# A change to a kernel

A Trainium2 kernel in Tile for eight cores. Each change is traced through the code before it is run; then its result is given, and at the end why.

## The inputs

From the reference program:

~~~python
kernel_name = 'mk_recurrent_d1_jaxref_r8_c8ed87'
~~~

The reference program's inputs, by name, type and shape, before any split over the cores:

~~~text
L0_attn_x: bfloat16 [1, 1024, 512]
L0_attn_wq: bfloat16 [512, 512]
L0_attn_bq: bfloat16 [512]
L0_attn_wk: bfloat16 [512, 128]
L0_attn_bk: bfloat16 [128]
L0_attn_wv: bfloat16 [512, 128]
L0_attn_bv: bfloat16 [128]
L0_ffn_W: bfloat16 [512, 512]
L0_ffn_b: bfloat16 [512]
L0_ffn_A: bfloat16 [8, 512, 16]
L0_ffn_B: bfloat16 [8, 16, 512]
L0_ffn_p_scores: bfloat16 [8]
~~~

## The kernel

This version passes the check below.

~~~python
import numpy as np
import concourse.bass as bass
from concourse import mybir
from concourse.replica_groups import get_cc_xor_peer_info
F32, BF, FH = mybir.dt.float32, mybir.dt.bfloat16, mybir.dt.float16
ALU = mybir.AluOpType
ACTF = mybir.ActivationFunctionType
AX = mybir.AxisListType
SHIFT = 45.0
def input_shard_spec():
    return {}
def rope_tables():
    inv = 1.0 / 10000.0 ** (np.arange(0, 16, 2, dtype=np.float32) / 16)
    ang = np.arange(1024, dtype=np.float32)[None, :] * inv[:, None]
    c8, s8 = np.cos(ang), np.sin(ang)
    c16, s16 = np.concatenate([c8, c8]), np.concatenate([-s8, s8])
    cos = np.tile(c16, (8, 1))
    sin = np.tile(s16, (8, 1))
    qt = np.tile(np.concatenate([c16, s16]), (4, 1))
    both = np.stack([cos, sin, qt], 1).astype(np.float16)
    return both
def kernel(tc, ins, outs):
    nc = tc.nc
    ins = {k: v[tuple([slice(None)] * len(v.shape))] for k, v in ins.items()}
    x = ins["L0_attn_x"][0]
    out = outs[0][0]
    wq, bq, wk, bk, wv, bv = (ins["L0_attn_" + n] for n in ("wq", "bq", "wk", "bk", "wv", "bv"))
    W, b, A, Bm, ps = (ins["L0_ffn_" + n] for n in ("W", "b", "A", "B", "p_scores"))
    tabs = rope_tables()
    tab_d = nc.inline_tensor(np.ascontiguousarray(np.concatenate([tabs, tabs], 2)), name="ropetab")
    id_d = nc.inline_tensor(np.eye(128, dtype=np.float16), name="idh")
    id32_d = nc.inline_tensor(np.eye(128, dtype=np.float32), name="idf")
    pid = nc.sync.partition_id()
    import contextlib
    with contextlib.ExitStack() as es:
        cst = es.enter_context(tc.sbuf_pool(name="cst", bufs=1))
        wrk = es.enter_context(tc.sbuf_pool(name="wrk", bufs=3))
        pp = es.enter_context(tc.sbuf_pool(name="pp", bufs=4))
        psS = es.enter_context(tc.psum_pool(name="psS", bufs=2))
        psA = es.enter_context(tc.psum_pool(name="psA", bufs=1))
        psW = es.enter_context(tc.psum_pool(name="psW", bufs=2))
        nc.scalar.preload_act_table_set("natural_log_exp_and_others")
        xs = [cst.tile([128, 512], BF, name=f"x{j}") for j in range(8)]
        tab = cst.tile([128, 3, 1024], FH, name="tab")
        for j in range(8):
            off = nc.sync.snap(((pid + j) % 8) * 128)
            nc.sync.dma_start(out=xs[j][:], in_=x[bass.ds(off, 128), :])
            if j == 1:
                o = nc.sync.snap(pid * 128)
                for t in range(3):
                    nc.sync.dma_start(out=tab[:, t, :], in_=tab_d[:, t, bass.ds(o, 1024)])
        idh = cst.tile([128, 128], FH, name="idh")
        idf = cst.tile([128, 128], F32, name="idf")
        nc.scalar.dma_start(out=idh[:], in_=id_d[:, :])
        wk_r = cst.tile([128, 5, 128], BF, name="wk_r")
        wv_r = cst.tile([128, 5, 128], BF, name="wv_r")
        wq_r = cst.tile([128, 5, 512], BF, name="wq_r")
        nc.gpsimd.memset(wk_r[:, 4, :], 0.0)
        nc.gpsimd.memset(wq_r[:, 4, :], 0.0)
        nc.gpsimd.memset(wv_r[:, 4, :], 0.0)
        bz = cst.tile([128, 512], BF, name="bz")
        nc.gpsimd.memset(bz[:], 0.0)
        ones = cst.tile([128, 128], FH, name="ones")
        nc.gpsimd.memset(ones[:], 1.0)
        nc.scalar.dma_start(out=wk_r[:, 0:4, :], in_=wk.rearrange("(c p) n -> p c n", p=128))
        nc.scalar.dma_start(out=wk_r[0:1, 4, :], in_=bk.unsqueeze(0))
        nc.scalar.dma_start(out=wq_r[:, 0:4, :], in_=wq.rearrange("(c p) n -> p c n", p=128))
        nc.scalar.dma_start(out=wq_r[0:1, 4, :], in_=bq.unsqueeze(0))
        nc.scalar.dma_start(out=wv_r[:, 0:4, :], in_=wv.rearrange("(c p) n -> p c n", p=128))
        nc.scalar.dma_start(out=wv_r[0:1, 4, :], in_=bv.unsqueeze(0))
        nc.gpsimd.dma_start(out=idf[:], in_=id32_d[:, :])
        nc.gpsimd.dma_start(out=bz[0:1, :], in_=b.unsqueeze(0))
        A_r = cst.tile([128, 4, 8, 16], BF, name="A_r")
        for c in range(4):
            nc.gpsimd.dma_start(out=A_r[:, c], in_=A[:, c * 128:(c + 1) * 128, :].rearrange("e p r -> p e r"))
        B_r = cst.tile([128, 512], BF, name="B_r")
        nc.gpsimd.dma_start(out=B_r[:], in_=Bm.rearrange("e r o -> (e r) o"))
        p_c = cst.tile([128, 1], BF, name="p_c")
        nc.gpsimd.dma_start(out=p_c[:], in_=ps.unsqueeze(1).broadcast_to([8, 16]).unsqueeze(2))
        W_r = cst.tile([128, 4, 512], BF, name="W_r")
        nc.gpsimd.dma_start(out=W_r[:], in_=W.rearrange("(c p) n -> p c n", p=128))
        wk1 = cst.tile([128, 5, 2, 4, 2, 16], BF, name="wk1")
        wk2 = cst.tile([128, 5, 2, 4, 2, 16], BF, name="wk2")
        kin = wk_r[:].rearrange("p c (g d) -> p (c g) d", d=16)
        k1 = wk1[:].rearrange("p c f j u d -> p (c f j) u d")
        k2 = wk2[:].rearrange("p c f j u d -> p (c f j) u d")
        for u in range(2):
            nc.vector.tensor_copy(out=k1[:, :, u, :], in_=kin)
            for h in range(2):
                nc.vector.tensor_copy(out=k2[:, :, u, h * 8:h * 8 + 8], in_=kin[:, :, 8 - h * 8:16 - h * 8])
        wqx = cst.tile([128, 5, 2, 4, 4, 32], BF, name="wqx")
        for r in range(4):
            qin = wq_r[:].rearrange("p c (f j r d) -> p (c f) j r d", d=16, r=4, j=4)[:, :, :, r, :]
            qx = wqx[:].rearrange("p c f r j e -> p (c f) r j e")[:, :, r]
            nc.vector.tensor_copy(out=qx[:, :, :, 0:16], in_=qin)
            for h in range(2):
                nc.vector.tensor_copy(out=qx[:, :, :, 16 + h * 8:24 + h * 8], in_=qin[:, :, :, 8 - h * 8:16 - h * 8])
        khat = cst.tile([128, 2, 1024], FH, name="khat")
        vaug = cst.tile([128, 8, 8, 32], BF, name="vaug")
        nc.gpsimd.memset(vaug[:], 0.0)
        nc.gpsimd.memset(vaug[:, :, :, 16:17], 1.0)
        xnT = [cst.tile([128, 4, 128], FH, name=f"xnT{j}") for j in range(8)]
        qh = cst.tile([128, 2, 4, 128], FH, name="qh")
        def chunk(j):
            st = wrk.tile([128, 6], F32, name="st")
            nc.vector.bn_stats(out=st[:], in_=xs[j][:])
            mv = wrk.tile([128, 2], F32, name="mv")
            nc.vector.bn_aggr(out=mv[:], in_=st[:])
            ve = wrk.tile([128, 1], F32, name="ve")
            nc.vector.tensor_scalar(out=ve[:], in0=mv[:, 1:2], scalar1=1e-5, scalar2=None, op0=ALU.add)
            lv = wrk.tile([128, 1], F32, name="lv")
            nc.scalar.activation(out=lv[:], in_=ve[:], func=ACTF.Ln)
            rs = wrk.tile([128, 1], F32, name="rs")
            nc.scalar.activation(out=rs[:], in_=lv[:], func=ACTF.Exp, scale=-0.5)
            xn = wrk.tile([128, 512], FH, name="xn")
            eng = nc.vector if j < 2 else nc.gpsimd
            nc.vector.tensor_scalar(out=xn[:], in0=xs[j][:], scalar1=mv[:, 0:1], scalar2=rs[:],
                                    op0=ALU.subtract, op1=ALU.mult)
            tp = psW.tile([128, 4, 128], FH, name="tp", tag="w")
            for c in range(4):
                nc.tensor.transpose(tp[:, c, :], xn[:, c * 128:(c + 1) * 128], idh[:])
            nc.vector.tensor_copy(out=xnT[j][:], in_=tp[:])
            kp = psW.tile([128, 2, 2, 128], F32, name="kp", tag="w")
            for v, wx in ((0, wk1), (1, wk2)):
                for f in range(2):
                    for c in range(5):
                        nc.tensor.matmul(kp[:, v, f, :], lhsT=wx[:, c, f].rearrange("p j u d -> p (j u d)"),
                                         rhs=xnT[j][:, c, :] if c < 4 else ones[:], start=c == 0, stop=c == 4)
            t1 = wrk.tile([128, 2, 128], FH, name="t1")
            t2 = wrk.tile([128, 2, 128], FH, name="t2")
            for v, t in ((0, t1), (1, t2)):
                nc.vector.tensor_tensor(out=t[:], in0=kp[:, v], op=ALU.mult,
                                        in1=tab[:, v, j * 128:(j + 1) * 128].unsqueeze(1).broadcast_to([128, 2, 128]))
            nc.gpsimd.tensor_tensor(out=khat[:, :, j * 128:(j + 1) * 128], in0=t1[:], in1=t2[:], op=ALU.add)
            vp = psW.tile([128, 128], F32, name="vp", tag="w")
            for c in range(5):
                nc.tensor.matmul(vp[:], lhsT=xnT[j][:, c, :] if c < 4 else ones[:], rhs=wv_r[:, c, :],
                                 start=c == 0, stop=c == 4)
            nc.vector.tensor_copy(out=vaug[:, j, :, 0:16], in_=vp[:].rearrange("p (g d) -> p g d", d=16))
        def qproj():
            for f in range(2):
                qp = psW.tile([128, 4, 128], F32, name="qp", tag="w")
                for r in range(4):
                    for c in range(5):
                        nc.tensor.matmul(qp[:, r, :], lhsT=wqx[:, c, f, r].rearrange("p j e -> p (j e)"),
                                         rhs=xnT[0][:, c, :] if c < 4 else ones[:], start=c == 0, stop=c == 4)
                nc.vector.tensor_tensor(out=qh[:, f], in0=qp[:], op=ALU.mult,
                                        in1=tab[:, 2, 0:128].unsqueeze(1).broadcast_to([128, 4, 128]))
        acc = [psA.tile([128, 4, 128], F32, name=f"acc{f}") for f in range(2)]
        cnt = {}
        def attn(j, f):
            for jj in range(2):
                S = psS.tile([128, 2, 512], F32, name="S")
                P = pp.tile([128, 2, 512], BF, name="P")
                for u in range(2):
                    g = jj * 2 + u
                    nc.tensor.matmul(S[:, u, :], lhsT=khat[32 * g:32 * g + 32, f, j * 128:(j + 1) * 128],
                                     rhs=qh[32 * g:32 * g + 32, f].rearrange("p r q -> p (r q)"),
                                     start=True, stop=True, tile_position=(32 * g, 0))
                nc.scalar.activation(out=P[:], in_=S[:], func=ACTF.Exp, scale=0.25, bias=nbias[:])
                for u in range(2):
                    g = jj * 2 + u
                    n = cnt.get((f, g), 0)
                    cnt[(f, g)] = n + 1
                    nc.tensor.matmul(acc[f][32 * g:32 * g + 32].rearrange("p r q -> p (r q)"),
                                     lhsT=vaug[:, j, f * 4 + g, :], rhs=P[:, u, :],
                                     start=n == 0, stop=n == 7, tile_position=(0, 32 * g))
        nbias = cst.tile([128, 1], F32, name="nbias")
        nc.vector.memset(nbias[:], -SHIFT)
        g_t = cst.tile([128, 512], F32, name="g_t")
        def ffn():
            WT = cst.tile([128, 4, 512], BF, name="WT")
            idb = cst.tile([128, 128], BF, name="idb")
            nc.vector.tensor_copy(out=idb[:], in_=idh[:])
            for c in range(4):
                wp = psW.tile([128, 512], BF, name="wp", tag="w")
                for o in range(4):
                    nc.tensor.transpose(wp[:, o * 128:(o + 1) * 128], W_r[:, o, c * 128:(c + 1) * 128], idb[:])
                nc.vector.tensor_copy(out=WT[:, c, :], in_=wp[:])
            zp = psW.tile([128, 512], F32, name="zp", tag="w")
            for c in range(5):
                nc.tensor.matmul(zp[:], lhsT=xnT[0][:, c, :] if c < 4 else ones[:],
                                 rhs=WT[:, c, :] if c < 4 else bz[:], start=c == 0, stop=c == 4)
            z = cst.tile([128, 512], F32, name="z")
            nc.vector.tensor_copy(out=z[:], in_=zp[:])
            up = psW.tile([128, 128], F32, name="up", tag="w")
            for c in range(4):
                nc.tensor.matmul(up[:], lhsT=A_r[:, c].rearrange("p e r -> p (e r)"), rhs=xnT[0][:, c, :],
                                 start=c == 0, stop=c == 3)
            uT = cst.tile([128, 128], FH, name="uT")
            nc.vector.tensor_scalar(out=uT[:], in0=up[:], scalar1=p_c[:], scalar2=None, op0=ALU.mult)
            mp = psW.tile([128, 512], F32, name="mp", tag="w")
            nc.tensor.matmul(mp[:], lhsT=uT[:], rhs=B_r[:], start=True, stop=True)
            m = cst.tile([128, 512], F32, name="m")
            nc.vector.tensor_copy(out=m[:], in_=mp[:])
            n2 = cst.tile([128, 2], F32, name="n2")
            junk = cst.tile([128, 512], F32, name="junk")
            junk2 = cst.tile([128, 512], F32, name="junk2")
            nc.vector.scalar_tensor_tensor(out=junk[:], in0=z[:], scalar=1.0, in1=z[:], op0=ALU.mult, op1=ALU.mult,
                                           accum_out=n2[:, 0:1])
            nc.vector.scalar_tensor_tensor(out=junk2[:], in0=m[:], scalar=1.0, in1=m[:], op0=ALU.mult, op1=ALU.mult,
                                           accum_out=n2[:, 1:2])
            nc.vector.tensor_scalar(out=n2[:], in0=n2[:], scalar1=1e-18, scalar2=None, op0=ALU.max)
            ln = cst.tile([128, 2], F32, name="ln")
            nc.scalar.activation(out=ln[:], in_=n2[:], func=ACTF.Ln)
            nr = cst.tile([128, 2], F32, name="nr")
            nc.scalar.activation(out=nr[:], in_=ln[:], func=ACTF.Exp, scale=0.5)
            gm = cst.tile([128, 1], F32, name="gm")
            nc.vector.tensor_scalar(out=gm[:], in0=nr[:, 1:2], scalar1=1e-6, scalar2=None, op0=ALU.add)
            nc.vector.reciprocal(out=gm[:], in_=gm[:])
            nc.vector.scalar_tensor_tensor(out=gm[:], in0=gm[:], scalar=0.5, in1=nr[:, 0:1], op0=ALU.mult, op1=ALU.mult)
            nc.vector.tensor_scalar(out=gm[:], in0=gm[:], scalar1=1.0, scalar2=None, op0=ALU.min)
            h = cst.tile([128, 512], F32, name="h")
            nc.vector.scalar_tensor_tensor(out=h[:], in0=m[:], scalar=gm[:], in1=z[:], op0=ALU.mult, op1=ALU.add)
            e = cst.tile([128, 512], F32, name="e")
            nc.scalar.activation(out=e[:], in_=h[:], func=ACTF.Exp, scale=-1.0)
            nc.vector.tensor_scalar(out=e[:], in0=e[:], scalar1=1.0, scalar2=None, op0=ALU.add)
            nc.vector.reciprocal(out=e[:], in_=e[:])
            nc.vector.tensor_tensor(out=g_t[:], in0=h[:], in1=e[:], op=ALU.mult)
        ob = [cst.tile([128, 256], BF, name=f"ob{f}") for f in range(2)]
        def fin(f):
            ac = cst.tile([128, 4, 128], F32, name=f"ac{f}")
            nc.vector.tensor_copy(out=ac[:], in_=acc[f][:])
            T = psW.tile([128, 4, 4, 32], F32, name="T", tag="w")
            for r in range(4):
                nc.tensor.transpose(T[:, r].rearrange("q j e -> q (j e)"), ac[:, r, :], idf[:])
            rc = cst.tile([128, 4, 4], F32, name=f"rc{f}")
            nc.vector.reciprocal(out=rc[:].unsqueeze(3), in_=T[:, :, :, 16:17])
            s = cst.tile([128, 4, 4, 16], F32, name=f"s{f}")
            nc.vector.tensor_tensor(out=s[:], in0=T[:, :, :, 0:16].rearrange("q r j d -> q j r d"),
                                    in1=rc[:].rearrange("q r j -> q j r").unsqueeze(3).broadcast_to([128, 4, 4, 16]), op=ALU.mult)
            s2 = s[:].rearrange("q j r d -> q (j r d)")
            nc.vector.tensor_tensor(out=s2, in0=s2, in1=g_t[:, f * 256:(f + 1) * 256], op=ALU.mult)
            nc.vector.tensor_tensor(out=ob[f][:], in0=s2, in1=xs[0][:, f * 256:(f + 1) * 256], op=ALU.add)
        rcv = [cst.tile([128, 7, 256], BF, name=f"rcv{f}") for f in range(2)]
        for f in range(2):
            nc.gpsimd.memset(rcv[f][:], 0.0)
        def gather(f, tcc):
            for arm in tc.SwitchCoreId([mybir.EngineType.Pool], n=128):
                rank = arm.logical % 8
                if rank == 0:
                    tcc.wait_entry_barrier(synchronizes=[rcv[f][:]])
                    n = 0
                    for r in range(1, 8):
                        n += mask(arm.logical - rank + r, r).peer_dma_mask.bit_count()
                    tcc.wait_inc(tcc.sems[f], n, acquire=[rcv[f][:]])
                else:
                    p = mask(arm.logical, rank)
                    tcc.remote_dma(rcv[f][:, rank - 1, :], ob[f][:], remote_sem=tcc.sems[f], pid=p.peer_pid,
                                   routing_id=p.peer_routing_id, dma_engine_mask=p.peer_dma_mask)
            nc.sync.dma_start(out=out[0:128, f * 256:(f + 1) * 256], in_=ob[f][:])
            nc.sync.dma_start(out=out[128:1024, f * 256:(f + 1) * 256].rearrange("(s p) c -> p s c", p=128),
                              in_=rcv[f][:])
        def mask(logical, rank):
            return get_cc_xor_peer_info(logical, rank)
        chunk(0)
        qproj()
        for j in range(8):
            if j + 1 < 8:
                chunk(j + 1)
            attn(j, 0)
            attn(j, 1)
            if j == 2:
                ffn()
        fin(0)
        fin(1)
        with tc.collective(replica_groups=[list(range(8))], shared_outs=[r[:] for r in rcv], sems=2) as tcc:
            gather(0, tcc)
            gather(1, tcc)
~~~

## The check

Each version is built for the chip and then run in the instruction-level simulator with its race detector on. The run must end, and the outputs must be finite and agree with the reference within bounds. A version can fail by a data race, a semaphore race, a deadlock, NaN or inf, wrong values, a read of memory that it has not written, or a refusal by the build. The simulator fills memory that was never written with NaN and refuses most reads of bytes that still belong to an earlier tile. Tile gives a tile its slot at its first write; tiles of one tag take their slots in the order in which the code first writes them, while other ready work may be reordered; a deadlock over slots is found when the kernel is built. The race detector takes semaphore waits and drains, with what follows from them, as order. Queue order serves between TensorE's matmuls and transposes, except in the row-tile case below; on another engine it does not order a compute instruction's write after an earlier compute instruction's read, whatever the distance. It also counts as data races, when nothing orders them, two engines on one PSUM bank and 32-partition quadrant, reads included; two matmuls from different row tiles of one tiling mode into one bank and quadrant; and two Pool instructions in which different Q7 cores both read or both write the same 16 partitions, the cores being counted from each operand's start partition. A wait on an engine's compute instruction covers its earlier compute instructions. Most reads of SBUF or PSUM bytes last written under another tensor's name are refused, padding included.

## Change 1, to the kernel above

~~~diff
--- before.py
+++ after.py
@@ -1,3 +1,4 @@
+import contextlib
 import numpy as np
 import concourse.bass as bass
 from concourse import mybir
@@ -5,7 +6,7 @@
 F32, BF, FH = mybir.dt.float32, mybir.dt.bfloat16, mybir.dt.float16
 ALU = mybir.AluOpType
 ACTF = mybir.ActivationFunctionType
-AX = mybir.AxisListType
+ET = mybir.EngineType
 SHIFT = 45.0
 def input_shard_spec():
     return {}
@@ -13,12 +14,8 @@
     inv = 1.0 / 10000.0 ** (np.arange(0, 16, 2, dtype=np.float32) / 16)
     ang = np.arange(1024, dtype=np.float32)[None, :] * inv[:, None]
     c8, s8 = np.cos(ang), np.sin(ang)
-    c16, s16 = np.concatenate([c8, c8]), np.concatenate([-s8, s8])
-    cos = np.tile(c16, (8, 1))
-    sin = np.tile(s16, (8, 1))
-    qt = np.tile(np.concatenate([c16, s16]), (4, 1))
-    both = np.stack([cos, sin, qt], 1).astype(np.float16)
-    return both
+    cs = np.concatenate([c8, c8, -s8, s8]).astype(np.float16)
+    return np.tile(cs, (4, 1)), np.ascontiguousarray(cs.T)
 def kernel(tc, ins, outs):
     nc = tc.nc
     ins = {k: v[tuple([slice(None)] * len(v.shape))] for k, v in ins.items()}
@@ -26,244 +23,358 @@
     out = outs[0][0]
     wq, bq, wk, bk, wv, bv = (ins["L0_attn_" + n] for n in ("wq", "bq", "wk", "bk", "wv", "bv"))
     W, b, A, Bm, ps = (ins["L0_ffn_" + n] for n in ("W", "b", "A", "B", "p_scores"))
-    tabs = rope_tables()
-    tab_d = nc.inline_tensor(np.ascontiguousarray(np.concatenate([tabs, tabs], 2)), name="ropetab")
+    ktab_np, qtab_np = rope_tables()
+    ktab_d = nc.inline_tensor(ktab_np, name="ktab")
+    qtab_d = nc.inline_tensor(qtab_np, name="qtab")
     id_d = nc.inline_tensor(np.eye(128, dtype=np.float16), name="idh")
     id32_d = nc.inline_tensor(np.eye(128, dtype=np.float32), name="idf")
-    pid = nc.sync.partition_id()
-    import contextlib
     with contextlib.ExitStack() as es:
         cst = es.enter_context(tc.sbuf_pool(name="cst", bufs=1))
         wrk = es.enter_context(tc.sbuf_pool(name="wrk", bufs=3))
-        pp = es.enter_context(tc.sbuf_pool(name="pp", bufs=4))
+        pp = es.enter_context(tc.sbuf_pool(name="pp", bufs=5))
         psS = es.enter_context(tc.psum_pool(name="psS", bufs=2))
         psA = es.enter_context(tc.psum_pool(name="psA", bufs=1))
         psW = es.enter_context(tc.psum_pool(name="psW", bufs=2))
+        es.enter_context(tc.manual_schedule(engines={ET.PE, ET.Activation, ET.DVE, ET.Pool, ET.SP}))
+        def sb(shape, dt, name):
+            return cst.tile(shape, dt, name=name)
+        xs = [sb([128, 512], BF, f"x{j}") for j in range(8)]
+        ktab = sb([128, 1024], FH, "ktab_s")
+        qtab = sb([128, 32], FH, "qtab_s")
+        idh = sb([128, 128], FH, "idh_s")
+        idf = sb([128, 128], F32, "idf_s")
+        wk_r = sb([128, 4, 128], BF, "wk_r")
+        wv_r = sb([128, 4, 128], BF, "wv_r")
+        wq_r = sb([128, 4, 512], BF, "wq_r")
+        bqb = sb([1, 2, 512], BF, "bqb")
+        bkr = sb([1, 128], BF, "bkr")
+        bvb = sb([128, 128], BF, "bvb")
+        W_r = sb([128, 4, 512], BF, "W_r")
+        A_r = sb([128, 4, 8, 16], BF, "A_r")
+        B_r = sb([128, 512], BF, "B_r")
+        p_c = sb([128, 1], BF, "p_c")
+        nc.scalar.dma_start(out=wk_r[:], in_=wk.rearrange("(c p) n -> p c n", p=128))
+        wq_v = wq.rearrange("(c p) n -> p c n", p=128)
+        nc.scalar.dma_start(out=wq_r[:], in_=wq_v)
         nc.scalar.preload_act_table_set("natural_log_exp_and_others")
-        xs = [cst.tile([128, 512], BF, name=f"x{j}") for j in range(8)]
-        tab = cst.tile([128, 3, 1024], FH, name="tab")
-        for j in range(8):
-            off = nc.sync.snap(((pid + j) % 8) * 128)
-            nc.sync.dma_start(out=xs[j][:], in_=x[bass.ds(off, 128), :])
-            if j == 1:
-                o = nc.sync.snap(pid * 128)
-                for t in range(3):
-                    nc.sync.dma_start(out=tab[:, t, :], in_=tab_d[:, t, bass.ds(o, 1024)])
-        idh = cst.tile([128, 128], FH, name="idh")
-        idf = cst.tile([128, 128], F32, name="idf")
-        nc.scalar.dma_start(out=idh[:], in_=id_d[:, :])
-        wk_r = cst.tile([128, 5, 128], BF, name="wk_r")
-        wv_r = cst.tile([128, 5, 128], BF, name="wv_r")
-        wq_r = cst.tile([128, 5, 512], BF, name="wq_r")
-        nc.gpsimd.memset(wk_r[:, 4, :], 0.0)
-        nc.gpsimd.memset(wq_r[:, 4, :], 0.0)
-        nc.gpsimd.memset(wv_r[:, 4, :], 0.0)
-        bz = cst.tile([128, 512], BF, name="bz")
-        nc.gpsimd.memset(bz[:], 0.0)
-        ones = cst.tile([128, 128], FH, name="ones")
+        for arm in tc.SwitchCoreId([ET.SP], n=128):
+            rank = arm.logical % 8
+            def lx(j):
+                g = (rank + j) % 8
+                nc.sync.dma_start(out=xs[j][:], in_=x[g * 128:(g + 1) * 128, :])
+            o = rank * 128
+            lx(0)
+            nc.sync.dma_start(out=idh[:], in_=id_d[:, :])
+            nc.sync.dma_start(out=qtab[:], in_=qtab_d[o:o + 128, :])
+            nc.sync.dma_start(out=ktab[:, 0:1024 - o], in_=ktab_d[:, o:1024])
+            lx(1)
+            nc.sync.dma_start(out=wv_r[:], in_=wv.rearrange("(c p) n -> p c n", p=128))
+            if o:
+                nc.sync.dma_start(out=ktab[:, 1024 - o:1024], in_=ktab_d[:, 0:o])
+            for j in range(2, 8):
+                lx(j)
+        warm = sb([128, 512], BF, "warm")
+        nc.gpsimd.memset(warm[:], 0.0)
+        ones = sb([1, 128], FH, "ones")
         nc.gpsimd.memset(ones[:], 1.0)
-        nc.scalar.dma_start(out=wk_r[:, 0:4, :], in_=wk.rearrange("(c p) n -> p c n", p=128))
-        nc.scalar.dma_start(out=wk_r[0:1, 4, :], in_=bk.unsqueeze(0))
-        nc.scalar.dma_start(out=wq_r[:, 0:4, :], in_=wq.rearrange("(c p) n -> p c n", p=128))
-        nc.scalar.dma_start(out=wq_r[0:1, 4, :], in_=bq.unsqueeze(0))
-        nc.scalar.dma_start(out=wv_r[:, 0:4, :], in_=wv.rearrange("(c p) n -> p c n", p=128))
-        nc.scalar.dma_start(out=wv_r[0:1, 4, :], in_=bv.unsqueeze(0))
-        nc.gpsimd.dma_start(out=idf[:], in_=id32_d[:, :])
-        nc.gpsimd.dma_start(out=bz[0:1, :], in_=b.unsqueeze(0))
-        A_r = cst.tile([128, 4, 8, 16], BF, name="A_r")
+        nc.gpsimd.dma_start(out=bqb[:, 0], in_=bq.unsqueeze(0))
+        nc.gpsimd.dma_start(out=bkr[:], in_=bk.unsqueeze(0))
+        vaug = sb([128, 8, 8, 32], BF, "vaug")
+        nc.gpsimd.memset(vaug[:, :, :, 16:32], 0.0)
+        nc.gpsimd.memset(vaug[:, :, :, 16:17], 1.0)
+        nc.gpsimd.dma_start(out=bqb[:, 1], in_=b.unsqueeze(0))
+        nc.gpsimd.dma_start(out=W_r[:], in_=W.rearrange("(c p) n -> p c n", p=128))
         for c in range(4):
             nc.gpsimd.dma_start(out=A_r[:, c], in_=A[:, c * 128:(c + 1) * 128, :].rearrange("e p r -> p e r"))
-        B_r = cst.tile([128, 512], BF, name="B_r")
         nc.gpsimd.dma_start(out=B_r[:], in_=Bm.rearrange("e r o -> (e r) o"))
-        p_c = cst.tile([128, 1], BF, name="p_c")
         nc.gpsimd.dma_start(out=p_c[:], in_=ps.unsqueeze(1).broadcast_to([8, 16]).unsqueeze(2))
-        W_r = cst.tile([128, 4, 512], BF, name="W_r")
-        nc.gpsimd.dma_start(out=W_r[:], in_=W.rearrange("(c p) n -> p c n", p=128))
-        wk1 = cst.tile([128, 5, 2, 4, 2, 16], BF, name="wk1")
-        wk2 = cst.tile([128, 5, 2, 4, 2, 16], BF, name="wk2")
-        kin = wk_r[:].rearrange("p c (g d) -> p (c g) d", d=16)
-        k1 = wk1[:].rearrange("p c f j u d -> p (c f j) u d")
-        k2 = wk2[:].rearrange("p c f j u d -> p (c f j) u d")
-        for u in range(2):
-            nc.vector.tensor_copy(out=k1[:, :, u, :], in_=kin)
+        nc.gpsimd.dma_start(out=idf[:], in_=id32_d[:, :])
+        nc.gpsimd.dma_start(out=bvb[:], in_=bv.unsqueeze(0).broadcast_to([128, 128]))
+        wps = psW.tile([128, 512], F32, name="wps", tag="w")
+        for i in range(9):
+            nc.tensor.matmul(wps[:], lhsT=warm[:, 0:128], rhs=warm[:], start=True, stop=True)
+        wkx = sb([128, 4, 2, 4, 2, 16], BF, "wkx")
+        bkx = sb([1, 2, 4, 2, 16], BF, "bkx")
+        def expand(eng, dst, src):
+            eng(out=dst[:, :, 0, :], in_=src)
             for h in range(2):
-                nc.vector.tensor_copy(out=k2[:, :, u, h * 8:h * 8 + 8], in_=kin[:, :, 8 - h * 8:16 - h * 8])
-        wqx = cst.tile([128, 5, 2, 4, 4, 32], BF, name="wqx")
-        for r in range(4):
-            qin = wq_r[:].rearrange("p c (f j r d) -> p (c f) j r d", d=16, r=4, j=4)[:, :, :, r, :]
-            qx = wqx[:].rearrange("p c f r j e -> p (c f) r j e")[:, :, r]
-            nc.vector.tensor_copy(out=qx[:, :, :, 0:16], in_=qin)
-            for h in range(2):
-                nc.vector.tensor_copy(out=qx[:, :, :, 16 + h * 8:24 + h * 8], in_=qin[:, :, :, 8 - h * 8:16 - h * 8])
-        khat = cst.tile([128, 2, 1024], FH, name="khat")
-        vaug = cst.tile([128, 8, 8, 32], BF, name="vaug")
-        nc.gpsimd.memset(vaug[:], 0.0)
-        nc.gpsimd.memset(vaug[:, :, :, 16:17], 1.0)
-        xnT = [cst.tile([128, 4, 128], FH, name=f"xnT{j}") for j in range(8)]
-        qh = cst.tile([128, 2, 4, 128], FH, name="qh")
-        def chunk(j):
+                eng(out=dst[:, :, 1, h * 8:h * 8 + 8], in_=src[:, :, 8 - h * 8:16 - h * 8])
+        def act_copy(out, in_):
+            nc.scalar.activation(out=out, in_=in_, func=ACTF.Copy)
+        expand(act_copy, wkx[:].rearrange("p c f j u d -> p (c f j) u d"), wk_r[:].rearrange("p c (g d) -> p (c g) d", d=16))
+        khat = sb([128, 2, 1024], FH, "khat")
+        xnT = [sb([128, 4, 128], FH, f"xnT{j}") for j in range(8)]
+        xn = [sb([128, 512], FH, f"xn{j}") for j in range(8)]
+        mv = sb([128, 8, 2], F32, "mv")
+        lv = sb([128, 8], F32, "lv")
+        rs = sb([128, 8], F32, "rs")
+        epsb = sb([128, 1], F32, "epsb")
+        shb = sb([128, 1], F32, "shb")
+        nc.vector.memset(epsb[:], 1e-5)
+        nc.vector.memset(shb[:], -SHIFT)
+        def stats(j):
             st = wrk.tile([128, 6], F32, name="st")
             nc.vector.bn_stats(out=st[:], in_=xs[j][:])
-            mv = wrk.tile([128, 2], F32, name="mv")
-            nc.vector.bn_aggr(out=mv[:], in_=st[:])
-            ve = wrk.tile([128, 1], F32, name="ve")
-            nc.vector.tensor_scalar(out=ve[:], in0=mv[:, 1:2], scalar1=1e-5, scalar2=None, op0=ALU.add)
-            lv = wrk.tile([128, 1], F32, name="lv")
-            nc.scalar.activation(out=lv[:], in_=ve[:], func=ACTF.Ln)
-            rs = wrk.tile([128, 1], F32, name="rs")
-            nc.scalar.activation(out=rs[:], in_=lv[:], func=ACTF.Exp, scale=-0.5)
-            xn = wrk.tile([128, 512], FH, name="xn")
-            eng = nc.vector if j < 2 else nc.gpsimd
-            nc.vector.tensor_scalar(out=xn[:], in0=xs[j][:], scalar1=mv[:, 0:1], scalar2=rs[:],
+            nc.vector.bn_aggr(out=mv[:, j], in_=st[:])
+        def rstd(a, z):
+            nc.scalar.activation(out=lv[:, a:z], in_=mv[:, a:z, 1], func=ACTF.Ln, bias=epsb[:])
+            nc.scalar.activation(out=rs[:, a:z], in_=lv[:, a:z], func=ACTF.Exp, scale=-0.5)
+        def norm(j):
+            nc.vector.tensor_scalar(out=xn[j][:], in0=xs[j][:], scalar1=mv[:, j, 0:1], scalar2=rs[:, j:j + 1],
                                     op0=ALU.subtract, op1=ALU.mult)
+        def T(j):
             tp = psW.tile([128, 4, 128], FH, name="tp", tag="w")
             for c in range(4):
-                nc.tensor.transpose(tp[:, c, :], xn[:, c * 128:(c + 1) * 128], idh[:])
+                nc.tensor.transpose(tp[:, c, :], xn[j][:, c * 128:(c + 1) * 128], idh[:])
             nc.vector.tensor_copy(out=xnT[j][:], in_=tp[:])
-            kp = psW.tile([128, 2, 2, 128], F32, name="kp", tag="w")
-            for v, wx in ((0, wk1), (1, wk2)):
-                for f in range(2):
-                    for c in range(5):
-                        nc.tensor.matmul(kp[:, v, f, :], lhsT=wx[:, c, f].rearrange("p j u d -> p (j u d)"),
-                                         rhs=xnT[j][:, c, :] if c < 4 else ones[:], start=c == 0, stop=c == 4)
-            t1 = wrk.tile([128, 2, 128], FH, name="t1")
-            t2 = wrk.tile([128, 2, 128], FH, name="t2")
-            for v, t in ((0, t1), (1, t2)):
-                nc.vector.tensor_tensor(out=t[:], in0=kp[:, v], op=ALU.mult,
-                                        in1=tab[:, v, j * 128:(j + 1) * 128].unsqueeze(1).broadcast_to([128, 2, 128]))
-            nc.gpsimd.tensor_tensor(out=khat[:, :, j * 128:(j + 1) * 128], in0=t1[:], in1=t2[:], op=ALU.add)
+        def K(j, halves=(0, 1), kp=None):
+            kp = kp or psW.tile([128, 2, 128], F32, name="kp", tag="w")
+            for f in halves:
+                for c in range(4):
+                    nc.tensor.matmul(kp[:, f, :], lhsT=wkx[:, c, f].rearrange("p j u d -> p (j u d)"),
+                                     rhs=xnT[j][:, c, :], start=c == 0, stop=c == 3)
+            for f in halves:
+                nc.vector.scalar_tensor_tensor(out=khat[:, f, j * 128:(j + 1) * 128], in0=kp[:, f], scalar=bkc[:, f:f + 1],
+                                               in1=ktab[:, j * 128:(j + 1) * 128], op0=ALU.add, op1=ALU.mult)
+            return kp
+        def V(j, act=False):
             vp = psW.tile([128, 128], F32, name="vp", tag="w")
-            for c in range(5):
-                nc.tensor.matmul(vp[:], lhsT=xnT[j][:, c, :] if c < 4 else ones[:], rhs=wv_r[:, c, :],
-                                 start=c == 0, stop=c == 4)
-            nc.vector.tensor_copy(out=vaug[:, j, :, 0:16], in_=vp[:].rearrange("p (g d) -> p g d", d=16))
-        def qproj():
-            for f in range(2):
-                qp = psW.tile([128, 4, 128], F32, name="qp", tag="w")
-                for r in range(4):
-                    for c in range(5):
-                        nc.tensor.matmul(qp[:, r, :], lhsT=wqx[:, c, f, r].rearrange("p j e -> p (j e)"),
-                                         rhs=xnT[0][:, c, :] if c < 4 else ones[:], start=c == 0, stop=c == 4)
-                nc.vector.tensor_tensor(out=qh[:, f], in0=qp[:], op=ALU.mult,
-                                        in1=tab[:, 2, 0:128].unsqueeze(1).broadcast_to([128, 4, 128]))
-        acc = [psA.tile([128, 4, 128], F32, name=f"acc{f}") for f in range(2)]
-        cnt = {}
-        def attn(j, f):
-            for jj in range(2):
-                S = psS.tile([128, 2, 512], F32, name="S")
-                P = pp.tile([128, 2, 512], BF, name="P")
-                for u in range(2):
-                    g = jj * 2 + u
-                    nc.tensor.matmul(S[:, u, :], lhsT=khat[32 * g:32 * g + 32, f, j * 128:(j + 1) * 128],
-                                     rhs=qh[32 * g:32 * g + 32, f].rearrange("p r q -> p (r q)"),
-                                     start=True, stop=True, tile_position=(32 * g, 0))
-                nc.scalar.activation(out=P[:], in_=S[:], func=ACTF.Exp, scale=0.25, bias=nbias[:])
-                for u in range(2):
-                    g = jj * 2 + u
-                    n = cnt.get((f, g), 0)
-                    cnt[(f, g)] = n + 1
-                    nc.tensor.matmul(acc[f][32 * g:32 * g + 32].rearrange("p r q -> p (r q)"),
-                                     lhsT=vaug[:, j, f * 4 + g, :], rhs=P[:, u, :],
-                                     start=n == 0, stop=n == 7, tile_position=(0, 32 * g))
-        nbias = cst.tile([128, 1], F32, name="nbias")
-        nc.vector.memset(nbias[:], -SHIFT)
-        g_t = cst.tile([128, 512], F32, name="g_t")
-        def ffn():
-            WT = cst.tile([128, 4, 512], BF, name="WT")
-            idb = cst.tile([128, 128], BF, name="idb")
-            nc.vector.tensor_copy(out=idb[:], in_=idh[:])
-            for c in range(4):
-                wp = psW.tile([128, 512], BF, name="wp", tag="w")
-                for o in range(4):
-                    nc.tensor.transpose(wp[:, o * 128:(o + 1) * 128], W_r[:, o, c * 128:(c + 1) * 128], idb[:])
-                nc.vector.tensor_copy(out=WT[:, c, :], in_=wp[:])
+            for c in range(4):
+                nc.tensor.matmul(vp[:], lhsT=xnT[j][:, c, :], rhs=wv_r[:, c, :], start=c == 0, stop=c == 3)
+            (act_copy if act else nc.vector.tensor_copy)(out=vaug[:, j, :, 0:16], in_=vp[:].rearrange("p (g d) -> p g d", d=16))
+        qh = sb([128, 2, 4, 128], FH, "qh")
+        qr = sb([128, 2, 4, 4, 2, 2, 8], FH, "qr")
+        def qbias(f, qp):
+            nc.tensor.matmul(qp[:, f * 256:(f + 1) * 256], lhsT=ones[:], rhs=bqb[:, 0, f * 256:(f + 1) * 256],
+                             start=True, stop=False)
+        def qmm(f, qp):
+            for c in range(4):
+                nc.tensor.matmul(qp[:, f * 256:(f + 1) * 256], lhsT=xnT[0][:, c, :], rhs=wq_r[:, c, f * 256:(f + 1) * 256],
+                                 start=False, stop=c == 3)
+        def qrope(f, qp):
+            qv = qp[:, f * 256:(f + 1) * 256].rearrange("p (h d) -> p h d", d=16)
+            t1 = wrk.tile([128, 4, 4, 16], FH, name="t1")
+            t2 = wrk.tile([128, 4, 4, 16], FH, name="t2")
+            cosb = qtab[:, 0:16].unsqueeze(1).broadcast_to([128, 16, 16])
+            nc.vector.tensor_tensor(out=t1[:].rearrange("p j r d -> p (j r) d"), in0=qv, in1=cosb, op=ALU.mult)
+            t2v = t2[:].rearrange("p j r d -> p (j r) d")
+            for h in range(2):
+                sinb = qtab[:, 16 + h * 8:24 + h * 8].unsqueeze(1).broadcast_to([128, 16, 8])
+                nc.vector.tensor_tensor(out=t2v[:, :, h * 8:h * 8 + 8], in0=qv[:, :, 8 - h * 8:16 - h * 8], in1=sinb, op=ALU.mult)
+            o = qr[:, f].rearrange("p r j u h e -> p r j u (h e)")
+            for u in range(2):
+                nc.vector.tensor_tensor(out=o[:, :, :, u], in0=t1[:].rearrange("p j r d -> p r j d"),
+                                        in1=t2[:].rearrange("p j r d -> p r j d"), op=ALU.add)
+        def qT(f, pool, tag):
+            qt = pool.tile([128, 4, 128], FH, name=f"qt{f}", tag=tag)
+            for r in range(4):
+                nc.tensor.transpose(qt[:, r, :], qr[:, f, r].rearrange("p j u h e -> p (j u h e)"), idh[:])
+            nc.vector.tensor_copy(out=qh[:, f], in_=qt[:])
+        order = [(j, f) for j in range(6) for f in range(2)] + [(6, 0), (7, 0), (6, 1), (7, 1)]
+        units = [(j, f, jj) for j, f in order for jj in range(2)]
+        acc = {}
+        Sb, Pb = {}, {}
+        def QK(i):
+            j, f, jj = units[i]
+            S = Sb[i] = psS.tile([128, 2, 512], F32, name="S")
+            for u in range(2):
+                g = jj * 2 + u
+                nc.tensor.matmul(S[:, u, :], lhsT=khat[32 * g:32 * g + 32, f, j * 128:(j + 1) * 128],
+                                 rhs=qh[32 * g:32 * g + 32, f].rearrange("p r q -> p (r q)"),
+                                 start=True, stop=True, tile_position=(32 * g, 0))
+        def EXP(i):
+            P = Pb[i] = pp.tile([128, 2, 512], BF, name="P")
+            nc.scalar.activation(out=P[:], in_=Sb[i][:], func=ACTF.Exp, scale=0.25, bias=shb[:])
+        seen = {}
+        def PV(i):
+            j, f, jj = units[i]
+            if f not in acc:
+                acc[f] = psA.tile([128, 4, 128], F32, name=f"acc{f}", tag=f"a{f}")
+            for u in range(2):
+                g = jj * 2 + u
+                n = seen.get((f, g), 0)
+                seen[(f, g)] = n + 1
+                nc.tensor.matmul(acc[f][32 * g:32 * g + 32].rearrange("p r q -> p (r q)"),
+                                 lhsT=vaug[:, j, f * 4 + g, :], rhs=Pb[i][:, u, :],
+                                 start=n == 0, stop=n == 7, tile_position=(0, 32 * g))
+        g_t = sb([128, 512], F32, "g_t")
+        xg = sb([128, 512], F32, "xg")
+        WT = sb([128, 4, 512], BF, "WT")
+        z = sb([128, 512], F32, "z")
+        m = sb([128, 512], F32, "m")
+        uT = sb([128, 128], FH, "uT")
+        idb = sb([128, 128], BF, "idb")
+        def wT(c):
+            wp = psW.tile([128, 512], BF, name="wp", tag="w")
+            for o in range(4):
+                nc.tensor.transpose(wp[:, o * 128:(o + 1) * 128], W_r[:, o, c * 128:(c + 1) * 128], idb[:])
+            nc.vector.tensor_copy(out=WT[:, c, :], in_=wp[:])
+        def ffz():
             zp = psW.tile([128, 512], F32, name="zp", tag="w")
-            for c in range(5):
-                nc.tensor.matmul(zp[:], lhsT=xnT[0][:, c, :] if c < 4 else ones[:],
-                                 rhs=WT[:, c, :] if c < 4 else bz[:], start=c == 0, stop=c == 4)
-            z = cst.tile([128, 512], F32, name="z")
+            for c in range(4):
+                nc.tensor.matmul(zp[:], lhsT=xnT[0][:, c, :], rhs=WT[:, c, :], start=c == 0, stop=False)
+            nc.tensor.matmul(zp[:], lhsT=ones[:], rhs=bqb[:, 1], start=False, stop=True)
             nc.vector.tensor_copy(out=z[:], in_=zp[:])
+        def ffu():
             up = psW.tile([128, 128], F32, name="up", tag="w")
             for c in range(4):
                 nc.tensor.matmul(up[:], lhsT=A_r[:, c].rearrange("p e r -> p (e r)"), rhs=xnT[0][:, c, :],
                                  start=c == 0, stop=c == 3)
-            uT = cst.tile([128, 128], FH, name="uT")
             nc.vector.tensor_scalar(out=uT[:], in0=up[:], scalar1=p_c[:], scalar2=None, op0=ALU.mult)
+        def ffm():
             mp = psW.tile([128, 512], F32, name="mp", tag="w")
             nc.tensor.matmul(mp[:], lhsT=uT[:], rhs=B_r[:], start=True, stop=True)
-            m = cst.tile([128, 512], F32, name="m")
             nc.vector.tensor_copy(out=m[:], in_=mp[:])
-            n2 = cst.tile([128, 2], F32, name="n2")
-            junk = cst.tile([128, 512], F32, name="junk")
-            junk2 = cst.tile([128, 512], F32, name="junk2")
+        fs = {}
+        def ffn1():
+            n2 = sb([128, 2], F32, "n2")
+            junk = sb([128, 512], F32, "junk")
             nc.vector.scalar_tensor_tensor(out=junk[:], in0=z[:], scalar=1.0, in1=z[:], op0=ALU.mult, op1=ALU.mult,
                                            accum_out=n2[:, 0:1])
-            nc.vector.scalar_tensor_tensor(out=junk2[:], in0=m[:], scalar=1.0, in1=m[:], op0=ALU.mult, op1=ALU.mult,
+            nc.vector.scalar_tensor_tensor(out=junk[:], in0=m[:], scalar=1.0, in1=m[:], op0=ALU.mult, op1=ALU.mult,
                                            accum_out=n2[:, 1:2])
             nc.vector.tensor_scalar(out=n2[:], in0=n2[:], scalar1=1e-18, scalar2=None, op0=ALU.max)
-            ln = cst.tile([128, 2], F32, name="ln")
-            nc.scalar.activation(out=ln[:], in_=n2[:], func=ACTF.Ln)
-            nr = cst.tile([128, 2], F32, name="nr")
-            nc.scalar.activation(out=nr[:], in_=ln[:], func=ACTF.Exp, scale=0.5)
-            gm = cst.tile([128, 1], F32, name="gm")
+            ln = sb([128, 2], F32, "ln")
+            nr = sb([128, 2], F32, "nr")
+            fs.update(n2=n2, ln=ln, nr=nr)
+        def ffn2():
+            nc.scalar.activation(out=fs["ln"][:], in_=fs["n2"][:], func=ACTF.Ln)
+            nc.scalar.activation(out=fs["nr"][:], in_=fs["ln"][:], func=ACTF.Exp, scale=0.5)
+        def ffn3():
+            nr = fs["nr"]
+            gm = sb([128, 1], F32, "gm")
             nc.vector.tensor_scalar(out=gm[:], in0=nr[:, 1:2], scalar1=1e-6, scalar2=None, op0=ALU.add)
             nc.vector.reciprocal(out=gm[:], in_=gm[:])
             nc.vector.scalar_tensor_tensor(out=gm[:], in0=gm[:], scalar=0.5, in1=nr[:, 0:1], op0=ALU.mult, op1=ALU.mult)
             nc.vector.tensor_scalar(out=gm[:], in0=gm[:], scalar1=1.0, scalar2=None, op0=ALU.min)
-            h = cst.tile([128, 512], F32, name="h")
+            h = fs["h"] = sb([128, 512], F32, "h")
             nc.vector.scalar_tensor_tensor(out=h[:], in0=m[:], scalar=gm[:], in1=z[:], op0=ALU.mult, op1=ALU.add)
-            e = cst.tile([128, 512], F32, name="e")
-            nc.scalar.activation(out=e[:], in_=h[:], func=ACTF.Exp, scale=-1.0)
+        def ffn4():
+            e = fs["e"] = sb([128, 512], F32, "e")
+            nc.scalar.activation(out=e[:], in_=fs["h"][:], func=ACTF.Exp, scale=-1.0)
+        def ffn5():
+            e, h = fs["e"], fs["h"]
             nc.vector.tensor_scalar(out=e[:], in0=e[:], scalar1=1.0, scalar2=None, op0=ALU.add)
-            nc.vector.reciprocal(out=e[:], in_=e[:])
+            for q in range(4):
+                sl = slice(q * 128, (q + 1) * 128)
+                nc.vector.reciprocal(out=e[:, sl], in_=e[:, sl])
             nc.vector.tensor_tensor(out=g_t[:], in0=h[:], in1=e[:], op=ALU.mult)
-        ob = [cst.tile([128, 256], BF, name=f"ob{f}") for f in range(2)]
+            gv = g_t[:].rearrange("p (g r d) -> p g r d", r=4, d=16)
+            bb = bvb[:].rearrange("p (g d) -> p g d", d=16)
+            xv = xg[:].rearrange("p (g r d) -> p g r d", r=4, d=16)
+            for r in range(4):
+                nc.gpsimd.tensor_tensor(out=xv[:, :, r], in0=gv[:, :, r], in1=bb, op=ALU.mult)
+            nc.gpsimd.tensor_tensor(out=xg[:], in0=xg[:], in1=xs[0][:], op=ALU.add)
+        ob = [sb([128, 256], BF, f"ob{f}") for f in range(2)]
+        rcv = [sb([128, 7, 256], BF, f"rcv{f}") for f in range(2)]
+        for f in range(2):
+            nc.gpsimd.memset(rcv[f][:], 0.0)
         def fin(f):
-            ac = cst.tile([128, 4, 128], F32, name=f"ac{f}")
+            ac = sb([128, 4, 128], F32, f"ac{f}")
             nc.vector.tensor_copy(out=ac[:], in_=acc[f][:])
-            T = psW.tile([128, 4, 4, 32], F32, name="T", tag="w")
+            Tt = psW.tile([128, 4, 4, 32], F32, name="T", tag="w")
             for r in range(4):
-                nc.tensor.transpose(T[:, r].rearrange("q j e -> q (j e)"), ac[:, r, :], idf[:])
-            rc = cst.tile([128, 4, 4], F32, name=f"rc{f}")
-            nc.vector.reciprocal(out=rc[:].unsqueeze(3), in_=T[:, :, :, 16:17])
-            s = cst.tile([128, 4, 4, 16], F32, name=f"s{f}")
-            nc.vector.tensor_tensor(out=s[:], in0=T[:, :, :, 0:16].rearrange("q r j d -> q j r d"),
+                nc.tensor.transpose(Tt[:, r].rearrange("q j e -> q (j e)"), ac[:, r, :], idf[:])
+            rc = sb([128, 4, 4], F32, f"rc{f}")
+            nc.vector.reciprocal(out=rc[:].unsqueeze(3), in_=Tt[:, :, :, 16:17])
+            s = sb([128, 4, 4, 16], F32, f"s{f}")
+            nc.vector.tensor_tensor(out=s[:], in0=Tt[:, :, :, 0:16].rearrange("q r j d -> q j r d"),
                                     in1=rc[:].rearrange("q r j -> q j r").unsqueeze(3).broadcast_to([128, 4, 4, 16]), op=ALU.mult)
             s2 = s[:].rearrange("q j r d -> q (j r d)")
             nc.vector.tensor_tensor(out=s2, in0=s2, in1=g_t[:, f * 256:(f + 1) * 256], op=ALU.mult)
-            nc.vector.tensor_tensor(out=ob[f][:], in0=s2, in1=xs[0][:, f * 256:(f + 1) * 256], op=ALU.add)
-        rcv = [cst.tile([128, 7, 256], BF, name=f"rcv{f}") for f in range(2)]
-        for f in range(2):
-            nc.gpsimd.memset(rcv[f][:], 0.0)
+            nc.vector.tensor_tensor(out=ob[f][:], in0=s2, in1=xg[:, f * 256:(f + 1) * 256], op=ALU.add)
         def gather(f, tcc):
-            for arm in tc.SwitchCoreId([mybir.EngineType.Pool], n=128):
+            for arm in tc.SwitchCoreId([ET.Pool], n=128):
                 rank = arm.logical % 8
                 if rank == 0:
                     tcc.wait_entry_barrier(synchronizes=[rcv[f][:]])
                     n = 0
                     for r in range(1, 8):
-                        n += mask(arm.logical - rank + r, r).peer_dma_mask.bit_count()
+                        n += get_cc_xor_peer_info(arm.logical - rank + r, r).peer_dma_mask.bit_count()
                     tcc.wait_inc(tcc.sems[f], n, acquire=[rcv[f][:]])
                 else:
-                    p = mask(arm.logical, rank)
+                    p = get_cc_xor_peer_info(arm.logical, rank)
                     tcc.remote_dma(rcv[f][:, rank - 1, :], ob[f][:], remote_sem=tcc.sems[f], pid=p.peer_pid,
                                    routing_id=p.peer_routing_id, dma_engine_mask=p.peer_dma_mask)
             nc.sync.dma_start(out=out[0:128, f * 256:(f + 1) * 256], in_=ob[f][:])
             nc.sync.dma_start(out=out[128:1024, f * 256:(f + 1) * 256].rearrange("(s p) c -> p s c", p=128),
                               in_=rcv[f][:])
-        def mask(logical, rank):
-            return get_cc_xor_peer_info(logical, rank)
-        chunk(0)
-        qproj()
-        for j in range(8):
-            if j + 1 < 8:
-                chunk(j + 1)
-            attn(j, 0)
-            attn(j, 1)
-            if j == 2:
-                ffn()
-        fin(0)
-        fin(1)
+        stats(0)
+        rstd(0, 1)
+        norm(0)
+        qp = psA.tile([128, 512], F32, name="qp", tag="a1")
+        qbias(0, qp)
+        expand(nc.vector.tensor_copy, bkx[:].rearrange("p f j u d -> p (f j) u d"), bkr[:].rearrange("p (g d) -> p g d", d=16))
+        bkp = psA.tile([128, 2], F32, name="bkp", tag="a0")
+        for f in range(2):
+            nc.tensor.matmul(bkp[:, f:f + 1], lhsT=bkx[:, f].rearrange("p j u d -> p (j u d)"), rhs=ones[:, 0:1],
+                             start=True, stop=True)
+        bkc = sb([128, 2], F32, "bkc")
+        act_copy(bkc[:], bkp[:])
+        T(0)
+        qmm(0, qp)
+        kp0 = psW.tile([128, 2, 128], F32, name="kp", tag="w")
+        qrope(0, qp)
+        K(0, (0,), kp0)
+        qT(0, psA, "a0")
+        QK(0)
+        QK(1)
+        qbias(1, qp)
+        qmm(1, qp)
+        stats(1)
+        rstd(1, 2)
+        K(0, (1,), kp0)
+        EXP(0)
+        qrope(1, qp)
+        V(0)
+        EXP(1)
+        qT(1, psW, "w")
+        norm(1)
+        T(1)
+        QK(2)
+        QK(3)
+        K(1)
+        PV(0)
+        PV(1)
+        V(1)
+        pieces = {}
+        def at(i, *fns):
+            pieces.setdefault(i, []).extend(fns)
+        at(2, lambda: stats(2), lambda: rstd(2, 3), lambda: norm(2), lambda: T(2))
+        at(4, lambda: K(2), lambda: stats(3), lambda: stats(4))
+        at(5, lambda: rstd(3, 5), lambda: norm(3))
+        at(6, lambda: V(2), lambda: T(3), lambda: norm(4), lambda: stats(5), lambda: stats(6))
+        at(7, lambda: rstd(5, 7), lambda: norm(5), lambda: norm(6))
+        at(8, lambda: K(3), lambda: stats(7))
+        at(9, lambda: rstd(7, 8), lambda: norm(7))
+        at(10, lambda: V(3), lambda: T(4), lambda: nc.vector.tensor_copy(out=idb[:], in_=idh[:]))
+        at(11, lambda: wT(0))
+        at(12, lambda: K(4))
+        at(13, lambda: wT(1))
+        at(14, lambda: V(4), lambda: T(5))
+        at(15, lambda: wT(2))
+        at(16, lambda: K(5))
+        at(17, lambda: wT(3))
+        at(18, lambda: V(5), lambda: T(6))
+        at(19, lambda: ffu())
+        at(20, lambda: K(6), lambda: T(7))
+        at(21, lambda: ffz())
+        at(22, lambda: K(7), lambda: V(6))
+        at(23, lambda: ffm(), lambda: ffn1())
+        at(24, lambda: V(7), ffn2, ffn3)
+        at(25, ffn4, ffn5)
         with tc.collective(replica_groups=[list(range(8))], shared_outs=[r[:] for r in rcv], sems=2) as tcc:
-            gather(0, tcc)
+            for i in range(2, 32):
+                EXP(i)
+                if i + 2 < 32:
+                    QK(i + 2)
+                if i % 2 == 1:
+                    PV(i - 1)
+                    PV(i)
+                for fn in pieces.get(i, []):
+                    fn()
+                if i == 28:
+                    fin(0)
+                    gather(0, tcc)
+            fin(1)
             gather(1, tcc)
~~~

### Trace

1. Hunks in order.
 - Imports: `contextlib` moves up and `ET` replaces `AX`.
 - `rope_tables` now returns a [128,1024] `ktab` and a [1024,32] `qtab`.
 - Pools: `pp` goes to 5 buffers. A `manual_schedule` covers five engines.
 - Loads: x and the tables come from `SwitchCoreId([ET.SP])` arms. Bias rows become one-partition tiles.
 - `warm` matmuls write `wps` (tag w).
 - Projections: `wkx`, `bkx` and `bkc` are new. q is projected untransposed, roped, then transposed.
 - psA tags: a0 holds `bkp`, `qt0`, `acc0`; a1 holds `qp`, `acc1`.
 - Attention becomes 32 units in a software pipeline. The FFN is cut into pieces.
 - v's bias moves into `xg`.
 - The collective opens before the loop.

2. PSUM space. `S` is [128,2,512] F32, 4 KiB, so two banks times 2 buffers makes 4. psA has two tags at one bank each, 2. psW has tag w at 2 buffers of one bank, 2. The sum is 8 of 8 banks.

3. Table contents. `cs = [c8,c8,-s8,s8]` is 32 rows, tiled 4 times. A khat partition is (j u d). u=0 holds k and u=1 holds k with its halves swapped: `dst[:, :, 1, h*8:h*8+8]` takes `src[:, :, 8-h*8:16-h*8]`. Multiplying gives k·cos in u=0; u=1, h=0 gives -k2·s, and h=1 gives k1·s. Their sum is the roped k. For the dot product q must appear roped in both u copies, and `qrope` writes t1+t2 into `o[:, :, :, u]` for both u. t2 uses the same half swap with `qtab[:,16:24]` = -s8 and `24:32` = s8. The products agree with the old form.

4. Index order of q. `qp` columns of f are (j r d); t1 is [128, j, r, 16] and is read as "p r j d" into `qr[:, f]` ordered r, j, u, h, e. The transpose of `qr[:, f, r]` gives partitions (j u d), which is 32 per g, as `QK` slices them. Correct.

5. Key positions. For rank 3, o=384: `ktab[:,0:640]` takes columns 384..1023 and `ktab[:,640:1024]` takes 0..383. xs[j] holds block (3+j)%8, so j=5 is block 0 and reads ktab 640:768, positions 0..127. For rank 0 the second DMA is absent and the first one fills all 1024. Every byte is written in each arm. How the builder merges arms of different DMA counts is not printed, though the old gather already had unlike arms.

6. Does a start flag destroy a partial sum? `qbias(0)` starts columns 0:256 of `qp`; `qmm(0)` adds with start=False. `qbias(1)` starts only after `qmm(0)` ended, in code and PE order. The Trainium skill's PSUM page says first_mm clears bits over the bank, not data, so half 0's values survive and are already complete. In `K`, half f=0 finishes before f=1 starts. `bkp` has two single-matmul groups. `zp` starts at c=0 and ends with the K=1 bias. No sum is lost.

7. Does a K=1 bias matmul next to K=128 ones make a row-tile conflict? `ones` is [1,128] at partition 0, so its row position is 0, the same origin as the full-array matmuls. The page speaks of different row tiles of one tiling mode; these are not at different positions of one mode. For QK, u=0 and u=1 go to different banks of S, and unit i has jj = i%2, so each S slot always gets the same pair of row tiles, with an EXP between. That closes it.

8. Slots of psA under the fixed order. a0: `bkp` is read by `act_copy(bkc)`, then `qt0` is copied by DVE into qh, then `acc0` is first written by PV(0). a1: `qp` is last read in `qrope(1)`, and `acc1` is first written by PV(2) at i=3. Each earlier reader is emitted before the next tile's first write, and none depends on a later one.

9. Slots of tag w: wps, tp0, kp0, vp0, qt1, tp1, kp1, vp1. kp0's last reader is in `K(0,(1,))`, issued before qt1's first write, which reuses that slot. Every later tile is read by DVE in the same piece. No cycle.

10. Can in-order queues lock? PE: QK(2) needs S slot 0, freed by EXP(0), which ACT holds after rstd(1,2). rstd(1,2) needs stats(1) on DVE, which comes after qT(0)'s copy; that needs only earlier PE work. EXP(0) needs QK(0) only. At i=2, T(2) on PE waits norm(2), norm(2) waits rstd(2,3), which follows EXP(2) on ACT, and EXP(2) needs the earlier QK(2). At i=24, ffn3 waits ffn2, and ffn2 waits ffn1 from 23. All edges point back.

11. Are K and V in time? Unit index is 4j+2f+jj through 23; 24–27 are (6,0),(7,0), and 28–31 are (6,1),(7,1). QK(8) is issued at i=6, K(2) at 4. QK(16) at 14, K(4) at 12. QK(24) at 22, K(6) at 20. QK(26) at 24, K(7) at 22. PV(8) at 9, V(2) at 6; PV(24) at 25, V(6) at 22; PV(26) at 27, V(7) at 24. Each (f,g) is seen 8 times, so n reaches 7 with stop. `fin(0)` at i=28 follows PV(27); `fin(1)` follows PV(31).

12. Statistics. rs columns: 0; 1; 2; 3–4 at i=5; 5–6 at 7; 7 at 9. norm(4) is at 6 and norm(7) at 9, each after its rstd. `epsb` and `shb` are memset on DVE before use. T(j) follows norm(j) everywhere.

13. Unwritten bytes. vaug 16:32 is memset, 0:16 comes from V. P is wholly written by EXP. acc is written over four quadrants × 512 columns. `bvb` is filled by broadcast DMA, `idb` at i=10 before wT(0) at 11. `g_t` and `xg` are written at 25, before fin at 28.

14. v bias algebra. Attention weights sum to 1, so (s+bv)·g+x = s·g + (g·bv+x). `gv`, `bb` and `xv` use g=8, r=4, d=16, the same column order as `s2`. Pool touches only SBUF there, all operands starting at partition 0, so each core stays in its own partitions.

15. Operand legality. `scalar_tensor_tensor` in K takes one PSUM input, with ktab and bkc in SBUF. ACT copies read PSUM or SBUF. The rope ops read one PSUM operand. SBUF use does not grow.

16. Collective. rcv is memset before entry. Rank 0's Pool waits in gather(0) at i=28, after its last Pool compute (xg at 25); senders need their own ob[0]. Separate sems serve f=0 and f=1. Nothing in the remaining loop needs Pool or SP, so the blocked queue stalls no producer.

17. Weighing. The riskiest new accesses are the shared `qp` bank, closed by `qmm(0)` ending before `qbias(1)` plus Tile's same-bank ordering, and the SP arms writing common tiles, where every arm covers the bytes. Residual doubt lies in builder behaviour for `manual_schedule` with arms and compute inside the collective. The forecast is a pass.

Verdict before the run: it passes the check (chance of passing: 82 in 100).

### Result

The version passed the check.

## Why change 1 passed

A near version read memory that it had not written, or went out of bounds:

~~~text
concourse.bass_interp.WorkerFailure: Worker process crashed during simulation: 8 (exit code 1)
Worker 8 raised RuntimeError: Attempt to read data for sbuf tensor rcv0_1857 (id: 66) accessed memory that's uninitialized
~~~

From that version to this one:

~~~diff
--- before.py
+++ after.py
@@ -268,4 +268,6 @@
         ob = [sb([128, 256], BF, f"ob{f}") for f in range(2)]
         rcv = [sb([128, 7, 256], BF, f"rcv{f}") for f in range(2)]
+        for f in range(2):
+            nc.gpsimd.memset(rcv[f][:], 0.0)
         def fin(f):
             ac = sb([128, 4, 128], F32, f"ac{f}")
~~~

The change moves the two `rcv` memsets to a new place, and this version still depends on them. In `gather`, peers send only to rank 0: with XOR offset `rank`, each other rank's `tcc.remote_dma(rcv[f][:, rank - 1, :], ...)` reaches rank 0, so slots 0 to 6 fill there alone. But `nc.sync.dma_start(out=out[128:1024, ...], in_=rcv[f][:])` stands after the arms and runs on all eight cores. On ranks 1 to 7 nothing else ever writes `rcv`.

`nc.gpsimd.memset(rcv[f][:], 0.0)` writes every byte of both tiles there. The near version lacks just these lines, and its run stops on a read of `rcv0_1857`, "uninitialized". The message does not name the instruction, but the output DMA is the only read of `rcv[0]` in the code, and only ranks other than 0 lack the peers' writes. How worker 8 maps to a rank is not printed.

On rank 0 the memset must not land over arriving data: the memsets stand before the `tc.collective` that names `rcv` in `shared_outs`, and the run reported no race, and `wait_inc(..., acquire=[rcv[f][:]])` holds the output DMA for the count. The deciding rule, that an output DMA's read of never-written SBUF is refused, comes from the check and the message.

On a chip. No chip run of this version is shown, and a pass in the simulator leaves that open.

The trace in hindsight. The forecast was right. Step 16 came nearest with "rcv is memset before entry", but it did not see why: ranks 1 to 7 receive nothing and still read `rcv` for the output. Step 13, on unwritten bytes, does not list `rcv`, and step 17 names the `qp` bank and the SP arms as riskiest.

Step 16's "Rank 0's Pool waits in gather(0) at i=28" and "the blocked queue" hold for `wait_entry_barrier`, not for `wait_inc`, which by default executes nothing and holds no engine; here the later accesses to the acquired `rcv[f]` wait for the count.

The recounted slots, unit indices and piece times in steps 8 to 12 hold. Step 1's "Bias rows become one-partition tiles" is not true of v's bias, which is broadcast into `bvb`, [128, 128]. Step 5 left the merging of unlike arms open, and step 17 `manual_schedule` with arms; the pass settles both for this build.

To carry over. When a rewrite moves the setup of a gather buffer that only one core receives into, check that every core running the common output DMA has written all of that buffer first.
